# A change to a kernel

A Trainium2 kernel in raw Bass. Each change is traced through the code before it is run; then its result is given, and at the end why.

## The reference

~~~python
import numpy as np
import jax
import jax.numpy as jnp
def _softmax(x, axis=-1):
    return jax.nn.softmax(x, axis=axis)
def _gelu(x):
    return jax.nn.gelu(x, approximate=True)
def _silu(x):
    return jax.nn.silu(x)
def _sigmoid(x):
    return jax.nn.sigmoid(x)
def _layernorm(x, axis=-1, eps=1e-05):
    m = jnp.mean(x, axis=axis, keepdims=True)
    v = jnp.var(x, axis=axis, keepdims=True)
    return (x - m) / jnp.sqrt(v + eps)
def _scatter_add(tgt, idx, src, axis=0):
    return tgt.at[idx].add(src)
def _segment_sum(src, seg, n):
    return jax.ops.segment_sum(src, seg, n)
kernel_name = 'mk_cond_resid_d1_seqx_r2_4806c4'
def setup_inputs(seed: int=0):
    np.random.seed(seed)
    _w = jnp.asarray
    def _rec_inputs():
        import jax
        import jax.numpy as jnp
        _rk = jax.random.key(seed)
        x = 0.000341 + 1 * jax.random.normal(jax.random.fold_in(_rk, 1), (4, 1024, 512), jnp.float32)
        _lenS = 1024 - jax.random.randint(jax.random.fold_in(_rk, 7), (4,), 0, max(1, 1024 // 4) + 1, jnp.int32)
        _lenS2 = 1024 - jax.random.randint(jax.random.fold_in(_rk, 8), (4,), 0, max(1, 1024 // 4) + 1, jnp.int32)
        cond_512 = -0.003599 + 1.01223 * jax.random.normal(jax.random.fold_in(_rk, 11), (4, 256), jnp.float32)
        return (x, cond_512)
    x, cond_512 = _rec_inputs()
    def _L0_cond_setup():
        import jax, jax.numpy as jnp
        import numpy as np
        B, L, D = (8, 1024, 512)
        key = jax.random.key(seed)
        k0, k1, k2, k3 = jax.random.split(key, 4)
        hidden0 = jax.random.normal(k0, (B, D // 2), dtype=jnp.float32)
        hidden1 = jax.random.normal(k1, (B, D // 2), dtype=jnp.float32)
        x = jax.random.normal(k2, (B, L, D), dtype=jnp.float32)
        W = jax.random.normal(k3, (3 * D, D), dtype=jnp.float32) * (1.0 / np.sqrt(3 * D))
        b = jnp.zeros((D,), dtype=jnp.float32)
        return {'hidden0': hidden0, 'hidden1': hidden1, 'x': x, 'W': W, 'b': b}
    _L0_cond_all = _L0_cond_setup()
    _L0_cond_in = {k: v for k, v in _L0_cond_all.items() if k in ('W', 'b')}
    del _L0_cond_all
    return {'x': x, 'cond_512': cond_512, 'L0_cond_W': _L0_cond_in['W'], 'L0_cond_b': _L0_cond_in['b']}
def reference(x, cond_512, L0_cond_W, L0_cond_b):
    import jax
    import jax.numpy as jnp
    def _L0_cond_ref(hidden0, hidden1, x, W, b):
        import jax, jax.numpy as jnp
        import numpy as np
        B, L, D = (8, 1024, 512)
        hidden = jnp.concatenate([hidden0, hidden1], axis=-1)
        x_mean = jnp.mean(x, axis=1, keepdims=True)
        ones_L = jnp.ones((1, L, 1), dtype=x.dtype)
        fused = jnp.concatenate([x, x_mean * ones_L, hidden[:, None, :] * ones_L], axis=-1)
        relation = jax.nn.relu(jnp.einsum('bld,do->blo', fused, W) + b)
        return relation
    x = x + _L0_cond_ref(cond_512, cond_512, x, L0_cond_W, L0_cond_b)
    return x
_drawn_inputs = setup_inputs
def setup_inputs(seed=0):
    import zlib
    import numpy as np
    out = dict(_drawn_inputs(seed))
    spreads = {'L0_cond_b': (0.0, 0.1)}
    factors = {}
    for name, (base, spread) in spreads.items():
        noise = np.random.default_rng([zlib.crc32(name.encode()), seed]).standard_normal(out[name].shape)
        drawn = base * np.exp(spread * noise) if base else spread * noise
        out[name] = jnp.asarray(drawn.astype(out[name].dtype))
    for name, factor in factors.items():
        out[name] = (out[name] * factor).astype(out[name].dtype)
    return out
~~~

## The kernel

This version passes the check below.

~~~python
from contextlib import ExitStack
import concourse.bass as bass
from concourse import mybir
F32 = mybir.dt.float32
F32R = mybir.dt.float32r
BF16 = mybir.dt.bfloat16
ALU = mybir.AluOpType
ACT = mybir.ActivationFunctionType
P = 128
Q = 32
NQ = P // Q
NL = 512
HL = NL // 2
LB = NL // Q
XT_BANKS = 2
Y_BANKS = 4
SLOTS = 4
RING = 4
WARM = 12
def build(nc, x, cond, w, bvec, out):
    B, L, D = x.shape
    C = cond.shape[1]
    NK = D // P
    H = L // NL
    G = B * H
    CK = C // P
    EW = C // NQ
    LAST = G - 1
    assert D == NK * P and D == NQ * NK * Q and H == 2 and w.shape == (3 * D, D) and 2 * C == D
    assert NK % XT_BANKS == 0 and NK == Y_BANKS == RING
    pieces = [(0, l, HL, k) for l in (0, HL) for k in range(NK)]
    pieces += [(g, 0, NL, k) for g in range(1, G) for k in range(NK)]
    def pieces_to(g):
        return NK * g + NK * (g > 0 if isinstance(g, int) else 1)
    tiles = [(g, 0, NL, t) for g in range(LAST) for t in range(NK)]
    tiles += [(LAST, l, HL, t) for l in (0, HL) for t in range(NK)]
    def steps_of_x(n):
        g = tiles[n][0]
        return 2 if g == 0 else 1 if g + 3 < G else 0
    xv = x.rearrange("b (h lb lm) (j e) -> (b h) j lm lb e", h=H, lm=Q, j=NQ)
    ov = out.rearrange("b (h lb lm) (j e) -> (b h) j lm lb e", h=H, lm=Q, j=NQ)
    wv = w[0:2 * D, :].rearrange("(s j k m) o -> s j m k o", s=2, j=NQ, m=Q)
    w3v = w[2 * D:3 * D, :].rearrange("(r j k m) o -> r j m k o", r=2, j=NQ, m=Q)
    def by_tile(rows):
        return rows.rearrange("p (j t m) -> p t j m", j=NQ, t=NK)
    def as_tiles(rows):
        return rows.rearrange("p t (j m) -> p t j m", j=NQ)
    with ExitStack() as ctx:
        def sb(name, shape, dt=F32):
            return ctx.enter_context(nc.sbuf_tensor(name, shape, dt))
        def psum(name, shape):
            return ctx.enter_context(nc.psum_tensor(name, shape, F32))
        def sem(name):
            return ctx.enter_context(nc.semaphore(name))
        xa = sb("xa", [P, G, LB, P])
        w1 = sb("w1", [P, NK, D])
        w2 = sb("w2", [P, NK, D])
        w3 = sb("w3", [P, 2, CK, D])
        w3sum = sb("w3sum", [P, CK, NK, P])
        w2x = sb("w2x", [P, NK, NK, P])
        ones = sb("ones", [P, 1])
        w1h = sb("w1h", [P, NK, NK, P], F32R)
        w1l = sb("w1l", [P, NK, NK, P], F32R)
        xh = sb("xh", [P, SLOTS, NK, NL], F32R)
        xl = sb("xl", [P, SLOTS, NK, NL], F32R)
        relu_t = sb("relu_t", [P, RING, NL])
        back = sb("back", [P, RING, LB, Q])
        cond_a = sb("cond_a", [P, EW])
        cond_t = sb("cond_t", [P, CK, Q])
        b_a = sb("b_a", [P, P])
        b_t = sb("b_t", [P, NK, Q])
        xsum = sb("xsum", [P, H + 1, NK])
        bsum = sb("bsum", [P, NK])
        const_bias = sb("const_bias", [P, NK, B])
        bias = sb("bias", [P, NK])
        warm = sb("warm", [P, NL], BF16)
        act_warm = sb("act_warm", [P, 1])
        ps_xt = psum("ps_xt", [P, XT_BANKS, NL])
        ps_y = psum("ps_y", [P, Y_BANKS, NL])
        ps_b = psum("ps_b", [P, NL])
        ps_const = ps_b[:, 0:NK * B].rearrange("p (k b) -> p k b", k=NK)
        ps_mean = ps_b[:, NK * B:NK * B + NK]
        x0_landed = [sem(f"x0_landed{h}") for h in range(2)]
        x_landed = [sem(f"x_landed{h}") for h in range(H)]
        w1_landed = [sem(f"w1_landed{k}") for k in range(2)]
        w2_landed, w3_landed, small_landed = sem("w2_landed"), sem("w3_landed"), sem("small_landed")
        stored = sem("stored")
        warm_zeroed, small_zeroed, ones_set = sem("warm_zeroed"), sem("small_zeroed"), sem("ones_set")
        w1h_ready, w1l_ready, w3_added = sem("w1h_ready"), sem("w1l_ready"), sem("w3_added")
        small_turned, const_summed, const_ready = sem("small_turned"), sem("const_summed"), sem("const_ready")
        halves_summed, bsum_ready = sem("halves_summed"), sem("bsum_ready")
        w2x_ready, w2x_paired, w2x_summed = sem("w2x_ready"), sem("w2x_paired"), sem("w2x_summed")
        mean_done, bias_ready = sem("mean_done"), sem("bias_ready")
        xt_ready, xh_ready, xl_ready = sem("xt_ready"), sem("xh_ready"), sem("xl_ready")
        y_ready, relu_done = sem("y_ready"), sem("relu_done")
        turned_back, added = sem("turned_back"), sem("added")
        def load_x0(eng, half):
            lbs = slice(half * LB // 2, (half + 1) * LB // 2)
            for j in range(NQ):
                eng.dma_start(xa[Q * j:Q * j + Q, 0, lbs], xv[0, j, :, lbs]).then_inc(x0_landed[half], 16)
        def load_w1(eng, half):
            ks = slice(half * NK // 2, (half + 1) * NK // 2)
            for j in range(NQ):
                eng.dma_start(w1[Q * j:Q * j + Q, ks], wv[0, j, :, ks]).then_inc(w1_landed[half], 16)
        block = ctx.enter_context(nc.Block())
        @block.sync
        def _(sp):
            def load_x(g, h):
                for j in range(NQ):
                    sp.dma_start(xa[Q * j:Q * j + Q, g], xv[g, j]).then_inc(x_landed[h], 16)
            load_x0(sp, 0)
            load_w1(sp, 1)
            load_x0(sp, 1)
            load_x(1, 1)
            for j in range(NQ):
                sp.dma_start(w2[Q * j:Q * j + Q], wv[1, j]).then_inc(w2_landed, 16)
            for j in range(NQ):
                for r in range(2):
                    sp.dma_start(w3[Q * j:Q * j + Q, r], w3v[r, j]).then_inc(w3_landed, 16)
            load_x(2, 0)
            sp.wait_ge(small_zeroed, 2)
            for j in range(NQ):
                sp.dma_start(cond_a[Q * j:Q * j + B, :], cond[:, EW * j:EW * j + EW]).then_inc(small_landed, 16)
                sp.dma_start(b_a[Q * j:Q * j + 1, :],
                             bvec[P * j:P * j + P].rearrange("(a e) -> a e", a=1)).then_inc(small_landed, 16)
            with sp.Fori(1, B - 1) as b:
                sp.wait_ge(x_landed[1], 16 * NQ * b)
                load_x(H * b + 1, 1)
                sp.wait_ge(x_landed[0], 16 * NQ * b)
                load_x(H * b + 2, 0)
            sp.wait_ge(x_landed[1], 16 * NQ * (B - 1))
            load_x(LAST, 1)
            with sp.Fori(0, LAST) as g:
                sp.wait_ge(added, NK * g + NK)
                for j in range(NQ):
                    sp.dma_start(ov[g, j], xa[Q * j:Q * j + Q, g]).then_inc(stored, 16)
            for half in range(2):
                sp.wait_ge(added, NK * (LAST + half + 1))
                lbs = slice(half * LB // 2, (half + 1) * LB // 2)
                for j in range(NQ):
                    sp.dma_start(ov[LAST, j, :, lbs], xa[Q * j:Q * j + Q, LAST, lbs]).then_inc(stored, 16)
            sp.wait_ge(stored, 16 * NQ * (G + 1))
        @block.gpsimd
        def _(pool):
            nc.gpsimd.memset(warm[:], 0.0).then_inc(warm_zeroed, 1)
            nc.gpsimd.memset(cond_a[:], 0.0).then_inc(small_zeroed, 1)
            nc.gpsimd.memset(b_a[:], 0.0).then_inc(small_zeroed, 1)
            nc.gpsimd.memset(ones[:], 1.0).then_inc(ones_set, 1)
            for k in range(NK):
                pool.wait_ge(w1_landed[k // 2], 16 * NQ)
                pool.wait_ge(w1h_ready, k + 1)
                nc.gpsimd.tensor_tensor(as_tiles(w1l[:, k]), by_tile(w1[:, k]), as_tiles(w1h[:, k]),
                                        ALU.subtract).then_inc(w1l_ready, 1)
            pool.wait_ge(xh_ready, pieces_to(1))
            nc.gpsimd.tensor_tensor(xsum[:, 0], xsum[:, 0], xsum[:, 1], ALU.add).then_inc(halves_summed, 1)
            def batch_sum(b):
                if not isinstance(b, int):
                    pool.wait_ge(w2x_ready, NK * b)
                pool.wait_ge(xh_ready, pieces_to(H * b + H))
                if isinstance(b, int):
                    pool.wait_ge(halves_summed, 1)
                nc.gpsimd.tensor_tensor(bsum[:], xsum[:, 0], xsum[:, 2], ALU.add).then_inc(bsum_ready, 1)
            def mean_terms(b):
                for n in range(2):
                    pool.wait_ge(w2x_ready, NK * b + 2 * n + 2)
                    nc.gpsimd.tensor_tensor(w2x[:, 2 * n], w2x[:, 2 * n], w2x[:, 2 * n + 1], ALU.add
                                            ).then_inc(w2x_paired, 1)
                pool.wait_ge(w2x_paired, 2 * b)
                nc.gpsimd.tensor_tensor(w2x[:, 0], w2x[:, 0], w2x[:, 2], ALU.add).then_inc(w2x_summed, 1)
            def residual(g, t, n, lbs=slice(0, LB)):
                pool.wait_ge(turned_back, n)
                rows = xa[:, g, lbs, Q * t:Q * t + Q]
                nc.gpsimd.tensor_tensor(rows, rows, back[:, t % RING, 0:lbs.stop - lbs.start], ALU.add).then_inc(added, 1)
            batch_sum(0)
            pool.wait_ge(w3_landed, 16 * NQ * 2)
            for k in range(CK):
                nc.gpsimd.tensor_tensor(as_tiles(w3sum[:, k]), by_tile(w3[:, 0, k]), by_tile(w3[:, 1, k]),
                                        ALU.add).then_inc(w3_added, 1)
            with pool.Fori(0, B - 1) as b:
                for t in range(NK):
                    residual(H * b, t, NK * H * b + t + 1)
                batch_sum(b + 1)
                mean_terms(b + 1)
                for t in range(NK):
                    residual(H * b + 1, t, NK * H * b + NK + t + 1)
            for n, (g, l, nl, t) in enumerate(tiles):
                if g >= G - H:
                    residual(g, t, n + 1, slice(l // Q, (l + nl) // Q))
        @block.scalar
        def _(act):
            load_w1(act, 0)
            act.wait_ge(ones_set, 1)
            nc.scalar.activation(act_warm[:], ones[:], ACT.Relu)
            def w1_high(k):
                act.wait_ge(w1_landed[k // 2], 16 * NQ)
                nc.scalar.activation(as_tiles(w1h[:, k]), by_tile(w1[:, k]), ACT.Copy).then_inc(w1h_ready, 1)
            def x_high(n):
                g, l, nl, k = pieces[n]
                part = 2 if g % H else l // HL
                act.wait_ge(xt_ready, n + 1)
                nc.scalar.activation(xh[:, g % SLOTS, k, l:l + nl], ps_xt[:, n % XT_BANKS, 0:nl], ACT.Copy,
                                     accum_out=xsum[:, part, k:k + 1]).then_inc(xh_ready, 1)
            def mean_rows(b):
                if b > 0:
                    act.wait_ge(mean_done, b)
                act.wait_ge(bsum_ready, b + 1)
                for k in range(NK):
                    nc.scalar.activation(as_tiles(w2x[:, k]), by_tile(w2[:, k]), ACT.Copy,
                                         scale=bsum[:, k:k + 1]).then_inc(w2x_ready, 1)
            def relu(n):
                g, l, nl, t = tiles[n]
                act.wait_ge(y_ready, n + 1)
                if n >= RING:
                    act.wait_ge(turned_back, n + 1 - RING)
                nc.scalar.activation(relu_t[:, t, 0:nl], ps_y[:, t, 0:nl] if l == 0 else ps_y[:, t, l:l + nl],
                                     ACT.Relu, bias=bias[:, t:t + 1]).then_inc(relu_done, 1)
            for n in range(NK):
                x_high(n)
                if n % 2:
                    w1_high(n // 2)
            w1_high(2)
            w1_high(3)
            for n in range(NK, pieces_to(H)):
                x_high(n)
            act.wait_ge(w2_landed, 16 * NQ)
            mean_rows(0)
            n_x = pieces_to(H)
            for n, (g, l, nl, t) in enumerate(tiles):
                if n % (H * NK) == 0 and l == 0:
                    act.wait_ge(bias_ready, g // H + 1)
                relu(n)
                for _n in range(steps_of_x(n)):
                    x_high(n_x)
                    n_x += 1
                    g_next = pieces[n_x - 1][0]
                    if n_x == pieces_to(g_next + 1) and g_next % H == H - 1:
                        mean_rows(g_next // H)
        @block.vector
        def _(dve):
            def turn_x(n):
                g, l, nl, k = pieces[n]
                if k == 0:
                    if g == 0:
                        dve.wait_ge(x0_landed[l // HL], 16 * NQ)
                    else:
                        dve.wait_ge(x_landed[g % H], 16 * NQ * ((g + 1) // H))
                if n >= XT_BANKS:
                    dve.wait_ge(xl_ready, n + 1 - XT_BANKS)
                nc.vector.transpose(ps_xt[:, n % XT_BANKS, 0:nl],
                                    xa[:, g, l // Q:(l + nl) // Q, Q * k:Q * k + Q]).then_inc(xt_ready, 1)
            def x_low(n):
                g, l, nl, k = pieces[n]
                dve.wait_ge(xh_ready, n + 1)
                nc.vector.tensor_tensor(xl[:, g % SLOTS, k, l:l + nl], ps_xt[:, n % XT_BANKS, 0:nl],
                                        xh[:, g % SLOTS, k, l:l + nl], ALU.subtract).then_inc(xl_ready, 1)
            def turn_back(n):
                g, l, nl, t = tiles[n]
                dve.wait_ge(relu_done, n + 1)
                if n >= RING:
                    dve.wait_ge(added, n + 1 - RING)
                nc.vector.transpose(back[:, t, 0:nl // Q], relu_t[:, t, 0:nl].rearrange("p (lb om) -> p lb om", om=Q)
                                    ).then_inc(turned_back, 1)
            def sum_bias(b):
                dve.wait_ge(mean_done, b + 1)
                nc.vector.scalar_tensor_tensor(out=bias[:], in0=ps_mean, scalar=1.0 / L, in1=const_bias[:, :, b],
                                               op0=ALU.mult, op1=ALU.add).then_inc(bias_ready, 1)
            turn_x(0)
            for n in range(pieces_to(H)):
                if n + 1 < pieces_to(H):
                    turn_x(n + 1)
                x_low(n)
            dve.wait_ge(small_landed, 16 * NQ * 2)
            nc.vector.transpose(cond_t[:], cond_a[:].rearrange("p (k b) -> p k b", b=Q)).then_inc(small_turned, 1)
            nc.vector.transpose(b_t[:], b_a[:].rearrange("p (k b) -> p k b", b=Q)).then_inc(small_turned, 1)
            dve.wait_ge(const_summed, 1)
            dve.wait_ge(small_turned, 2)
            nc.vector.tensor_tensor(const_bias[:], ps_const, b_t[:, :, 0:1].to_broadcast([P, NK, B]),
                                    ALU.add).then_inc(const_ready, 1)
            dve.wait_ge(const_ready, 1)
            sum_bias(0)
            n_x = pieces_to(H)
            turn_x(n_x)
            for n, (g, l, nl, t) in enumerate(tiles):
                turn_back(n)
                if n % (H * NK) == H * NK - 1 and g // H + 1 < B:
                    sum_bias(g // H + 1)
                for _n in range(steps_of_x(n)):
                    if n_x + 1 < len(pieces):
                        turn_x(n_x + 1)
                    x_low(n_x)
                    n_x += 1
        @block.tensor
        def _(pe):
            pe.wait_ge(warm_zeroed, 1)
            for _n in range(WARM):
                nc.tensor.matmul(ps_b[:], warm[:, 0:P], warm[:], start=True, stop=True)
            def mm(t, ls, lhs, rhs, start=False, stop=False):
                return nc.tensor.matmul(ps_y[:, t, ls], lhs, rhs, start=start, stop=stop, skip_group_check=True)
            def product(slot, k, t, ls=slice(0, NL)):
                mm(t, ls, w1h[:, k, t], xh[:, slot, k, ls], start=(k == 0))
                mm(t, ls, w1h[:, k, t], xl[:, slot, k, ls])
                return mm(t, ls, w1l[:, k, t], xh[:, slot, k, ls], stop=(k == NK - 1))
            def group(g, slot):
                for t in range(NK):
                    pe.wait_ge(relu_done, NK * g + t + 1 - Y_BANKS)
                    for k in range(NK):
                        if t == 0:
                            pe.wait_ge(xl_ready, pieces_to(g) + k + 1)
                        last = product(slot, k, t)
                    last.then_inc(y_ready, 1)
            def mean_bias(terms):
                for t in range(NK):
                    for k in range(terms):
                        last = nc.tensor.matmul(ps_mean[:, t:t + 1], w2x[:, k, t], ones[:],
                                                start=(k == 0), stop=(k == terms - 1))
                last.then_inc(mean_done, 1)
            for half in range(2):
                ls = slice(half * HL, (half + 1) * HL)
                for k in range(NK):
                    pe.wait_ge(xl_ready, NK * half + k + 1)
                    if half == 0:
                        pe.wait_ge(w1h_ready, k + 1)
                    for t in range(NK):
                        mm(t, ls, w1h[:, k, t], xh[:, 0, k, ls], start=(k == 0))
                        mm(t, ls, w1h[:, k, t], xl[:, 0, k, ls])
                for k in range(NK):
                    if half == 0:
                        pe.wait_ge(w1l_ready, k + 1)
                    for t in range(NK):
                        last = mm(t, ls, w1l[:, k, t], xh[:, 0, k, ls], stop=(k == NK - 1))
                        if half == 1 and k == NK - 1:
                            last.then_inc(y_ready, 1)
            pe.wait_ge(small_turned, 1)
            pe.wait_ge(w3_added, CK)
            for t in range(NK):
                for k in range(CK):
                    last = nc.tensor.matmul(ps_const[:, t], w3sum[:, k, t], cond_t[:, k, 0:B], start=(k == 0), stop=(k == CK - 1))
            last.then_inc(const_summed, 1)
            pe.wait_ge(const_ready, 1)
            pe.wait_ge(w2x_ready, NK)
            mean_bias(NK)
            with pe.Fori(0, B - 1) as b:
                group(H * b + 1, (H * b + 1) % SLOTS)
                pe.wait_ge(bias_ready, b + 1)
                pe.wait_ge(w2x_summed, b + 1)
                mean_bias(1)
                group(H * b + 2, (H * b + 2) % SLOTS)
            for n, (g, l, nl, t) in enumerate(tiles):
                if g == LAST:
                    pe.wait_ge(relu_done, n + 1 - Y_BANKS)
                    for k in range(NK):
                        if n == NK * LAST:
                            pe.wait_ge(xl_ready, pieces_to(g) + k + 1)
                        last = product(g % SLOTS, k, t, slice(l, l + nl))
                    last.then_inc(y_ready, 1)
_INS = ['x', 'cond_512', 'L0_cond_W', 'L0_cond_b']
_OUTS = [((4, 1024, 512), 'float32')]
def kernel(**inputs):
    import numpy as _np
    import concourse.bacc as _bacc
    from concourse import mybir as _mybir
    from concourse.bass_utils import run_bass_kernel_spmd as _run
    nc = _bacc.Bacc("TRN2", target_bir_lowering=False, num_devices=1)
    arrays, args = {}, []
    for name in _INS:
        a = _np.ascontiguousarray(inputs[name])
        arrays[f"in_{name}_dram"] = a
        args.append(nc.dram_tensor(f"in_{name}_dram", a.shape, _mybir.dt.from_np(a.dtype), kind="ExternalInput").ap())
    for i, (shape, dtype) in enumerate(_OUTS):
        dt = _mybir.dt.from_np(_np.dtype(dtype))
        args.append(nc.dram_tensor(f"out_{i}_dram", shape, dt, kind="ExternalOutput").ap())
    build(nc, *args)
    r = _run(nc, [arrays], core_ids=[0])
    return r.results[0]["out_0_dram"]
~~~

## The check

Each version is built for the chip and then run in the instruction-level simulator with its race detector on. The run must end, and the outputs must be finite and agree with the reference within bounds. A version can fail by a data race, a semaphore race, a deadlock, NaN or inf, wrong values, a read of memory that it has not written, or a refusal by the build. The simulator fills memory that was never written with NaN and refuses most reads of bytes that still belong to an earlier tile.

## Change 1, to the kernel above

~~~diff
--- before.py
+++ after.py
@@ -16,7 +16,7 @@
 Y_BANKS = 4
 SLOTS = 4
 RING = 4
-WARM = 12
+WARM = 14
 def build(nc, x, cond, w, bvec, out):
     B, L, D = x.shape
     C = cond.shape[1]
@@ -24,7 +24,6 @@
     H = L // NL
     G = B * H
     CK = C // P
-    EW = C // NQ
     LAST = G - 1
     assert D == NK * P and D == NQ * NK * Q and H == 2 and w.shape == (3 * D, D) and 2 * C == D
     assert NK % XT_BANKS == 0 and NK == Y_BANKS == RING
@@ -35,12 +34,15 @@
     tiles = [(g, 0, NL, t) for g in range(LAST) for t in range(NK)]
     tiles += [(LAST, l, HL, t) for l in (0, HL) for t in range(NK)]
     def steps_of_x(n):
-        g = tiles[n][0]
-        return 2 if g == 0 else 1 if g + 3 < G else 0
+        g, _l, _nl, t = tiles[n]
+        if g == 0:
+            return 2 if t < NK // 2 else 0
+        return 1 if g + SLOTS - 1 < G else 0
     xv = x.rearrange("b (h lb lm) (j e) -> (b h) j lm lb e", h=H, lm=Q, j=NQ)
     ov = out.rearrange("b (h lb lm) (j e) -> (b h) j lm lb e", h=H, lm=Q, j=NQ)
     wv = w[0:2 * D, :].rearrange("(s j k m) o -> s j m k o", s=2, j=NQ, m=Q)
-    w3v = w[2 * D:3 * D, :].rearrange("(r j k m) o -> r j m k o", r=2, j=NQ, m=Q)
+    w3v = w[2 * D:3 * D, :].rearrange("(r p k) o -> r p k o", r=2, k=CK)
+    cv = cond.rearrange("b (p k) -> p b k", k=CK)
     def by_tile(rows):
         return rows.rearrange("p (j t m) -> p t j m", j=NQ, t=NK)
     def as_tiles(rows):
@@ -56,52 +58,51 @@
         w1 = sb("w1", [P, NK, D])
         w2 = sb("w2", [P, NK, D])
         w3 = sb("w3", [P, 2, CK, D])
-        w3sum = sb("w3sum", [P, CK, NK, P])
-        w2x = sb("w2x", [P, NK, NK, P])
-        ones = sb("ones", [P, 1])
+        w3sum = sb("w3sum", [P, CK, D])
+        w2x = sb("w2x", [P, NK, D])
+        ones = sb("ones", [P, P])
         w1h = sb("w1h", [P, NK, NK, P], F32R)
         w1l = sb("w1l", [P, NK, NK, P], F32R)
         xh = sb("xh", [P, SLOTS, NK, NL], F32R)
         xl = sb("xl", [P, SLOTS, NK, NL], F32R)
         relu_t = sb("relu_t", [P, RING, NL])
         back = sb("back", [P, RING, LB, Q])
-        cond_a = sb("cond_a", [P, EW])
-        cond_t = sb("cond_t", [P, CK, Q])
-        b_a = sb("b_a", [P, P])
-        b_t = sb("b_t", [P, NK, Q])
+        cond_c = sb("cond_c", [P, B, CK])
+        cond_t = sb("cond_t", [P, CK, NQ, Q])
+        b_row = sb("b_row", [P, D])
         xsum = sb("xsum", [P, H + 1, NK])
         bsum = sb("bsum", [P, NK])
-        const_bias = sb("const_bias", [P, NK, B])
-        bias = sb("bias", [P, NK])
+        const_row = sb("const_row", [P, P])
+        bias_row = sb("bias_row", [P, P])
+        bias = sb("bias", [P, B, NK, Q])
         warm = sb("warm", [P, NL], BF16)
         act_warm = sb("act_warm", [P, 1])
         ps_xt = psum("ps_xt", [P, XT_BANKS, NL])
         ps_y = psum("ps_y", [P, Y_BANKS, NL])
-        ps_b = psum("ps_b", [P, NL])
-        ps_const = ps_b[:, 0:NK * B].rearrange("p (k b) -> p k b", k=NK)
-        ps_mean = ps_b[:, NK * B:NK * B + NK]
+        ps_b = psum("ps_b", [P, D])
         x0_landed = [sem(f"x0_landed{h}") for h in range(2)]
         x_landed = [sem(f"x_landed{h}") for h in range(H)]
         w1_landed = [sem(f"w1_landed{k}") for k in range(2)]
+        w1_q23_landed = [sem(f"w1_q23_landed{k}") for k in range(2)]
         w2_landed, w3_landed, small_landed = sem("w2_landed"), sem("w3_landed"), sem("small_landed")
         stored = sem("stored")
-        warm_zeroed, small_zeroed, ones_set = sem("warm_zeroed"), sem("small_zeroed"), sem("ones_set")
+        warm_zeroed, cond_zeroed, ones_set = sem("warm_zeroed"), sem("cond_zeroed"), sem("ones_set")
         w1h_ready, w1l_ready, w3_added = sem("w1h_ready"), sem("w1l_ready"), sem("w3_added")
-        small_turned, const_summed, const_ready = sem("small_turned"), sem("const_summed"), sem("const_ready")
+        cond_spread, const_summed, const_ready = sem("cond_spread"), sem("const_summed"), sem("const_ready")
         halves_summed, bsum_ready = sem("halves_summed"), sem("bsum_ready")
         w2x_ready, w2x_paired, w2x_summed = sem("w2x_ready"), sem("w2x_paired"), sem("w2x_summed")
-        mean_done, bias_ready = sem("mean_done"), sem("bias_ready")
+        mean_done, bias_summed, bias_ready = sem("mean_done"), sem("bias_summed"), sem("bias_ready")
         xt_ready, xh_ready, xl_ready = sem("xt_ready"), sem("xh_ready"), sem("xl_ready")
-        y_ready, relu_done = sem("y_ready"), sem("relu_done")
+        y_ready, y_saved, relu_done = sem("y_ready"), sem("y_saved"), sem("relu_done")
         turned_back, added = sem("turned_back"), sem("added")
         def load_x0(eng, half):
             lbs = slice(half * LB // 2, (half + 1) * LB // 2)
             for j in range(NQ):
                 eng.dma_start(xa[Q * j:Q * j + Q, 0, lbs], xv[0, j, :, lbs]).then_inc(x0_landed[half], 16)
-        def load_w1(eng, half):
+        def load_w1(eng, half, quadrants, landed):
             ks = slice(half * NK // 2, (half + 1) * NK // 2)
-            for j in range(NQ):
-                eng.dma_start(w1[Q * j:Q * j + Q, ks], wv[0, j, :, ks]).then_inc(w1_landed[half], 16)
+            for j in quadrants:
+                eng.dma_start(w1[Q * j:Q * j + Q, ks], wv[0, j, :, ks]).then_inc(landed[half], 16)
         block = ctx.enter_context(nc.Block())
         @block.sync
         def _(sp):
@@ -109,20 +110,16 @@
                 for j in range(NQ):
                     sp.dma_start(xa[Q * j:Q * j + Q, g], xv[g, j]).then_inc(x_landed[h], 16)
             load_x0(sp, 0)
-            load_w1(sp, 1)
+            load_w1(sp, 1, range(0, 2), w1_landed)
             load_x0(sp, 1)
             load_x(1, 1)
+            sp.dma_start(cond_c[:], cv).then_inc(small_landed, 16)
+            sp.dma_start(b_row[:], bvec.partition_broadcast(P)).then_inc(small_landed, 16)
             for j in range(NQ):
                 sp.dma_start(w2[Q * j:Q * j + Q], wv[1, j]).then_inc(w2_landed, 16)
-            for j in range(NQ):
-                for r in range(2):
-                    sp.dma_start(w3[Q * j:Q * j + Q, r], w3v[r, j]).then_inc(w3_landed, 16)
+            for r in range(2):
+                sp.dma_start(w3[:, r], w3v[r]).then_inc(w3_landed, 16)
             load_x(2, 0)
-            sp.wait_ge(small_zeroed, 2)
-            for j in range(NQ):
-                sp.dma_start(cond_a[Q * j:Q * j + B, :], cond[:, EW * j:EW * j + EW]).then_inc(small_landed, 16)
-                sp.dma_start(b_a[Q * j:Q * j + 1, :],
-                             bvec[P * j:P * j + P].rearrange("(a e) -> a e", a=1)).then_inc(small_landed, 16)
             with sp.Fori(1, B - 1) as b:
                 sp.wait_ge(x_landed[1], 16 * NQ * b)
                 load_x(H * b + 1, 1)
@@ -142,57 +139,53 @@
             sp.wait_ge(stored, 16 * NQ * (G + 1))
         @block.gpsimd
         def _(pool):
-            nc.gpsimd.memset(warm[:], 0.0).then_inc(warm_zeroed, 1)
-            nc.gpsimd.memset(cond_a[:], 0.0).then_inc(small_zeroed, 1)
-            nc.gpsimd.memset(b_a[:], 0.0).then_inc(small_zeroed, 1)
-            nc.gpsimd.memset(ones[:], 1.0).then_inc(ones_set, 1)
+            load_w1(pool, 0, range(2, NQ), w1_q23_landed)
+            load_w1(pool, 1, range(2, NQ), w1_q23_landed)
+            nc.gpsimd.memset(cond_t[:], 0.0).then_inc(cond_zeroed, 1)
             for k in range(NK):
-                pool.wait_ge(w1_landed[k // 2], 16 * NQ)
+                pool.wait_ge(w1_landed[k // 2], 16 * NQ // 2)
+                pool.wait_ge(w1_q23_landed[k // 2], 16 * NQ // 2)
                 pool.wait_ge(w1h_ready, k + 1)
                 nc.gpsimd.tensor_tensor(as_tiles(w1l[:, k]), by_tile(w1[:, k]), as_tiles(w1h[:, k]),
                                         ALU.subtract).then_inc(w1l_ready, 1)
-            pool.wait_ge(xh_ready, pieces_to(1))
-            nc.gpsimd.tensor_tensor(xsum[:, 0], xsum[:, 0], xsum[:, 1], ALU.add).then_inc(halves_summed, 1)
-            def batch_sum(b):
-                if not isinstance(b, int):
-                    pool.wait_ge(w2x_ready, NK * b)
-                pool.wait_ge(xh_ready, pieces_to(H * b + H))
-                if isinstance(b, int):
-                    pool.wait_ge(halves_summed, 1)
-                nc.gpsimd.tensor_tensor(bsum[:], xsum[:, 0], xsum[:, 2], ALU.add).then_inc(bsum_ready, 1)
             def mean_terms(b):
                 for n in range(2):
                     pool.wait_ge(w2x_ready, NK * b + 2 * n + 2)
                     nc.gpsimd.tensor_tensor(w2x[:, 2 * n], w2x[:, 2 * n], w2x[:, 2 * n + 1], ALU.add
                                             ).then_inc(w2x_paired, 1)
-                pool.wait_ge(w2x_paired, 2 * b)
+                pool.wait_ge(w2x_paired, 2 * b + 2)
                 nc.gpsimd.tensor_tensor(w2x[:, 0], w2x[:, 0], w2x[:, 2], ALU.add).then_inc(w2x_summed, 1)
             def residual(g, t, n, lbs=slice(0, LB)):
                 pool.wait_ge(turned_back, n)
                 rows = xa[:, g, lbs, Q * t:Q * t + Q]
                 nc.gpsimd.tensor_tensor(rows, rows, back[:, t % RING, 0:lbs.stop - lbs.start], ALU.add).then_inc(added, 1)
-            batch_sum(0)
-            pool.wait_ge(w3_landed, 16 * NQ * 2)
-            for k in range(CK):
-                nc.gpsimd.tensor_tensor(as_tiles(w3sum[:, k]), by_tile(w3[:, 0, k]), by_tile(w3[:, 1, k]),
-                                        ALU.add).then_inc(w3_added, 1)
-            with pool.Fori(0, B - 1) as b:
+            pool.wait_ge(small_landed, 16 * 2)
+            pool.wait_ge(cond_zeroed, 1)
+            for j in range(NQ):
+                nc.gpsimd.tensor_copy(cond_t[:, :, j, 0:B], cond_c[:].rearrange("p b k -> p k b")).then_inc(cond_spread, 1)
+            pool.wait_ge(w3_landed, 16 * 2)
+            nc.gpsimd.tensor_tensor(w3sum[:], w3[:, 0], w3[:, 1], ALU.add).then_inc(w3_added, 1)
+            mean_terms(0)
+            for t in range(NK):
+                residual(0, t, t + 1)
+            mean_terms(1)
+            with pool.Fori(1, B - 1) as b:
+                for t in range(NK):
+                    residual(H * b - 1, t, NK * (H * b - 1) + t + 1)
                 for t in range(NK):
                     residual(H * b, t, NK * H * b + t + 1)
-                batch_sum(b + 1)
                 mean_terms(b + 1)
-                for t in range(NK):
-                    residual(H * b + 1, t, NK * H * b + NK + t + 1)
             for n, (g, l, nl, t) in enumerate(tiles):
-                if g >= G - H:
+                if g >= G - H - 1:
                     residual(g, t, n + 1, slice(l // Q, (l + nl) // Q))
         @block.scalar
         def _(act):
-            load_w1(act, 0)
+            load_w1(act, 0, range(0, 2), w1_landed)
             act.wait_ge(ones_set, 1)
-            nc.scalar.activation(act_warm[:], ones[:], ACT.Relu)
+            nc.scalar.activation(act_warm[:], ones[:, 0:1], ACT.Relu)
             def w1_high(k):
-                act.wait_ge(w1_landed[k // 2], 16 * NQ)
+                act.wait_ge(w1_landed[k // 2], 16 * NQ // 2)
+                act.wait_ge(w1_q23_landed[k // 2], 16 * NQ // 2)
                 nc.scalar.activation(as_tiles(w1h[:, k]), by_tile(w1[:, k]), ACT.Copy).then_inc(w1h_ready, 1)
             def x_high(n):
                 g, l, nl, k = pieces[n]
@@ -200,31 +193,41 @@
                 act.wait_ge(xt_ready, n + 1)
                 nc.scalar.activation(xh[:, g % SLOTS, k, l:l + nl], ps_xt[:, n % XT_BANKS, 0:nl], ACT.Copy,
                                      accum_out=xsum[:, part, k:k + 1]).then_inc(xh_ready, 1)
+            def mean_row(k):
+                nc.scalar.activation(w2x[:, k], w2[:, k], ACT.Copy, scale=bsum[:, k:k + 1]).then_inc(w2x_ready, 1)
             def mean_rows(b):
-                if b > 0:
-                    act.wait_ge(mean_done, b)
+                act.wait_ge(mean_done, b)
                 act.wait_ge(bsum_ready, b + 1)
                 for k in range(NK):
-                    nc.scalar.activation(as_tiles(w2x[:, k]), by_tile(w2[:, k]), ACT.Copy,
-                                         scale=bsum[:, k:k + 1]).then_inc(w2x_ready, 1)
+                    mean_row(k)
+            def save(n):
+                act.wait_ge(y_ready, n + 1)
+                nc.scalar.activation(relu_t[:, n], ps_y[:, n], ACT.Copy).then_inc(y_saved, 1)
             def relu(n):
                 g, l, nl, t = tiles[n]
-                act.wait_ge(y_ready, n + 1)
-                if n >= RING:
+                products = ps_y[:, t, l:l + nl]
+                if g == 0:
+                    act.wait_ge(y_saved, n + 1)
+                    products = relu_t[:, t]
+                else:
+                    act.wait_ge(y_ready, n + 1)
                     act.wait_ge(turned_back, n + 1 - RING)
-                nc.scalar.activation(relu_t[:, t, 0:nl], ps_y[:, t, 0:nl] if l == 0 else ps_y[:, t, l:l + nl],
-                                     ACT.Relu, bias=bias[:, t:t + 1]).then_inc(relu_done, 1)
-            for n in range(NK):
-                x_high(n)
-                if n % 2:
-                    w1_high(n // 2)
-            w1_high(2)
-            w1_high(3)
+                nc.scalar.activation(relu_t[:, t, 0:nl], products, ACT.Relu,
+                                     bias=bias[:, g // H, t, g // H:g // H + 1]).then_inc(relu_done, 1)
+            mean_at = [NK + 1] + [NK * H * (b - 1) + NK - 1 for b in range(2, B)]
+            for k in range(NK):
+                x_high(k)
+                w1_high(k)
             for n in range(NK, pieces_to(H)):
                 x_high(n)
+            act.wait_ge(bsum_ready, 1)
             act.wait_ge(w2_landed, 16 * NQ)
-            mean_rows(0)
             n_x = pieces_to(H)
+            for k in range(NK):
+                x_high(n_x + k)
+                save(k)
+                mean_row(k)
+            n_x += NK
             for n, (g, l, nl, t) in enumerate(tiles):
                 if n % (H * NK) == 0 and l == 0:
                     act.wait_ge(bias_ready, g // H + 1)
@@ -232,9 +235,8 @@
                 for _n in range(steps_of_x(n)):
                     x_high(n_x)
                     n_x += 1
-                    g_next = pieces[n_x - 1][0]
-                    if n_x == pieces_to(g_next + 1) and g_next % H == H - 1:
-                        mean_rows(g_next // H)
+                if n in mean_at:
+                    mean_rows(mean_at.index(n) + 1)
         @block.vector
         def _(dve):
             def turn_x(n):
@@ -260,25 +262,44 @@
                     dve.wait_ge(added, n + 1 - RING)
                 nc.vector.transpose(back[:, t, 0:nl // Q], relu_t[:, t, 0:nl].rearrange("p (lb om) -> p lb om", om=Q)
                                     ).then_inc(turned_back, 1)
+            def batch_sum(b):
+                if b == 0:
+                    nc.vector.tensor_tensor(xsum[:, 0], xsum[:, 0], xsum[:, 1], ALU.add).then_inc(halves_summed, 1)
+                    dve.wait_ge(halves_summed, 1)
+                else:
+                    dve.wait_ge(w2x_ready, NK * b)
+                nc.vector.tensor_tensor(bsum[:], xsum[:, 0], xsum[:, 2], ALU.add).then_inc(bsum_ready, 1)
             def sum_bias(b):
                 dve.wait_ge(mean_done, b + 1)
-                nc.vector.scalar_tensor_tensor(out=bias[:], in0=ps_mean, scalar=1.0 / L, in1=const_bias[:, :, b],
-                                               op0=ALU.mult, op1=ALU.add).then_inc(bias_ready, 1)
+                for j in range(NQ):
+                    rows, cols = slice(Q * j, Q * j + Q), slice(P * j, P * j + P)
+                    nc.vector.scalar_tensor_tensor(out=bias_row[rows], in0=ps_b[rows, cols], scalar=1.0 / L, in1=const_row[rows],
+                                                   op0=ALU.mult, op1=ALU.add).then_inc(bias_summed, 1)
+                dve.wait_ge(bias_summed, NQ * (b + 1))
+                nc.vector.transpose(bias[:, b], bias_row[:].rearrange("p (t b) -> p t b", b=Q)).then_inc(bias_ready, 1)
+            def turn_and_split(first, end):
+                for n in range(first, end):
+                    early = n + 1 < end and pieces[n + 1][3] > 0
+                    if early:
+                        turn_x(n + 1)
+                    x_low(n)
+                    if n + 1 < end and not early:
+                        turn_x(n + 1)
+            nc.vector.memset(warm[:], 0.0).then_inc(warm_zeroed, 1)
+            nc.vector.memset(ones[:], 1.0).then_inc(ones_set, 1)
             turn_x(0)
-            for n in range(pieces_to(H)):
-                if n + 1 < pieces_to(H):
-                    turn_x(n + 1)
-                x_low(n)
-            dve.wait_ge(small_landed, 16 * NQ * 2)
-            nc.vector.transpose(cond_t[:], cond_a[:].rearrange("p (k b) -> p k b", b=Q)).then_inc(small_turned, 1)
-            nc.vector.transpose(b_t[:], b_a[:].rearrange("p (k b) -> p k b", b=Q)).then_inc(small_turned, 1)
+            turn_and_split(0, pieces_to(H))
+            batch_sum(0)
+            turn_x(pieces_to(H))
+            turn_and_split(pieces_to(H), pieces_to(H + 1))
             dve.wait_ge(const_summed, 1)
-            dve.wait_ge(small_turned, 2)
-            nc.vector.tensor_tensor(const_bias[:], ps_const, b_t[:, :, 0:1].to_broadcast([P, NK, B]),
-                                    ALU.add).then_inc(const_ready, 1)
-            dve.wait_ge(const_ready, 1)
+            dve.wait_ge(small_landed, 16 * 2)
+            for j in range(NQ):
+                rows, cols = slice(Q * j, Q * j + Q), slice(P * j, P * j + P)
+                nc.vector.tensor_tensor(const_row[rows], ps_b[rows, cols], b_row[rows, cols], ALU.add).then_inc(const_ready, 1)
+            n_x = pieces_to(H + 1)
+            dve.wait_ge(const_ready, NQ)
             sum_bias(0)
-            n_x = pieces_to(H)
             turn_x(n_x)
             for n, (g, l, nl, t) in enumerate(tiles):
                 turn_back(n)
@@ -289,6 +310,9 @@
                         turn_x(n_x + 1)
                     x_low(n_x)
                     n_x += 1
+                    g_next = pieces[n_x - 1][0]
+                    if n_x == pieces_to(g_next + 1) and g_next % H == H - 1:
+                        batch_sum(g_next // H)
         @block.tensor
         def _(pe):
             pe.wait_ge(warm_zeroed, 1)
@@ -300,20 +324,15 @@
                 mm(t, ls, w1h[:, k, t], xh[:, slot, k, ls], start=(k == 0))
                 mm(t, ls, w1h[:, k, t], xl[:, slot, k, ls])
                 return mm(t, ls, w1l[:, k, t], xh[:, slot, k, ls], stop=(k == NK - 1))
-            def group(g, slot):
-                for t in range(NK):
-                    pe.wait_ge(relu_done, NK * g + t + 1 - Y_BANKS)
-                    for k in range(NK):
-                        if t == 0:
-                            pe.wait_ge(xl_ready, pieces_to(g) + k + 1)
-                        last = product(slot, k, t)
-                    last.then_inc(y_ready, 1)
-            def mean_bias(terms):
-                for t in range(NK):
-                    for k in range(terms):
-                        last = nc.tensor.matmul(ps_mean[:, t:t + 1], w2x[:, k, t], ones[:],
-                                                start=(k == 0), stop=(k == terms - 1))
-                last.then_inc(mean_done, 1)
+            def tile(g, slot, t):
+                for k in range(NK):
+                    if t == 0:
+                        pe.wait_ge(xl_ready, pieces_to(g) + k + 1)
+                    last = product(slot, k, t)
+                last.then_inc(y_ready, 1)
+            def mean_bias(b):
+                pe.wait_ge(w2x_summed, b + 1)
+                nc.tensor.matmul(ps_b[:], ones[:], w2x[:, 0], start=True, stop=True).then_inc(mean_done, 1)
             for half in range(2):
                 ls = slice(half * HL, (half + 1) * HL)
                 for k in range(NK):
@@ -321,30 +340,39 @@
                     if half == 0:
                         pe.wait_ge(w1h_ready, k + 1)
                     for t in range(NK):
-                        mm(t, ls, w1h[:, k, t], xh[:, 0, k, ls], start=(k == 0))
+                        mm(t, ls, w1h[:, k, t], xh[:, 0, k, ls], start=(half == 0 and k == 0))
                         mm(t, ls, w1h[:, k, t], xl[:, 0, k, ls])
+            for t in range(NK):
                 for k in range(NK):
-                    if half == 0:
+                    if t == 0:
                         pe.wait_ge(w1l_ready, k + 1)
-                    for t in range(NK):
-                        last = mm(t, ls, w1l[:, k, t], xh[:, 0, k, ls], stop=(k == NK - 1))
-                        if half == 1 and k == NK - 1:
-                            last.then_inc(y_ready, 1)
-            pe.wait_ge(small_turned, 1)
-            pe.wait_ge(w3_added, CK)
+                    last = mm(t, slice(0, NL), w1l[:, k, t], xh[:, 0, k], stop=(k == NK - 1))
+                last.then_inc(y_ready, 1)
+            pe.wait_ge(cond_spread, NQ)
+            pe.wait_ge(w3_added, 1)
+            for k in range(CK):
+                last = nc.tensor.matmul(ps_b[:], cond_t[:, k].rearrange("p j b -> p (j b)"), w3sum[:, k],
+                                        start=(k == 0), stop=(k == CK - 1))
+            last.then_inc(const_summed, 1)
             for t in range(NK):
-                for k in range(CK):
-                    last = nc.tensor.matmul(ps_const[:, t], w3sum[:, k, t], cond_t[:, k, 0:B], start=(k == 0), stop=(k == CK - 1))
-            last.then_inc(const_summed, 1)
-            pe.wait_ge(const_ready, 1)
-            pe.wait_ge(w2x_ready, NK)
-            mean_bias(NK)
-            with pe.Fori(0, B - 1) as b:
-                group(H * b + 1, (H * b + 1) % SLOTS)
-                pe.wait_ge(bias_ready, b + 1)
-                pe.wait_ge(w2x_summed, b + 1)
-                mean_bias(1)
-                group(H * b + 2, (H * b + 2) % SLOTS)
+                pe.wait_ge(y_saved, t + 1)
+                tile(1, 1, t)
+                if t == 1:
+                    pe.wait_ge(const_ready, NQ)
+                    mean_bias(0)
+            def even_group(b):
+                for t in range(NK):
+                    pe.wait_ge(relu_done, NK * (H * b - 1) + t + 1)
+                    tile(H * b, (H * b) % SLOTS, t)
+                    if t == 2:
+                        pe.wait_ge(bias_ready, b)
+                        mean_bias(b)
+            with pe.Fori(1, B - 1) as b:
+                even_group(b)
+                for t in range(NK):
+                    pe.wait_ge(relu_done, NK * H * b + t + 1)
+                    tile(H * b + 1, (H * b + 1) % SLOTS, t)
+            even_group(B - 1)
             for n, (g, l, nl, t) in enumerate(tiles):
                 if g == LAST:
                     pe.wait_ge(relu_done, n + 1 - Y_BANKS)
~~~

### Trace

1. The hunks in order.
   - WARM goes from 12 to 14, and EW goes.
   - steps_of_x gives 2 pieces only for t<2 of group 0.
   - w3v and cv are re-laid as "(r p k)".
   - Buffers: ones is [P,P]; cond_c, b_row, const_row and bias_row are new; bias becomes [P,B,NK,Q]; ps_b is used whole.
   - Semaphores: w1_q23_landed, cond_zeroed, cond_spread, y_saved and bias_summed are new.
   - SP: w1 half 1 quadrants 0-1 only, and new small loads.
   - Pool: loads w1 quadrants 2-3; batch_sum leaves; mean_terms and residual are reordered.
   - ACT: save, relu from relu_t, mean_at.
   - DVE: memsets, batch_sum, quadrant-wise sum_bias, turn_and_split.
   - PE: one start per bank in group 0, new const and mean products, even_group.

2. Counts. B=4, NK=4, H=2, G=8; pieces: 8+7·4=36; tiles: 28+8=36. The ACT prelude runs pieces 0-11, then 12-15. The loop gives 4 in group 0 (tiles 0 and 1) and 4 each in groups 1-4, so 16+20=36. DVE does turn_and_split(0,12), (12,16), then the same 20. The counts agree.

3. SBUF in bytes per partition.
   - Large: xa 65536; w1, w2, w3 24576; w3sum 4096; w2x 8192; w1h, w1l 16384; xh, xl 65536; relu_t, back 16384. Sum 200704.
   - Small: ones 512, cond_c 32, cond_t 1024, b_row 2048, const_row and bias_row 1024, bias 2048, warm 1024, xsum and bsum 64, act_warm 4. Sum 7780.
   - Total 208484 against about 208 KiB. It fits.

4. w1 loads. Half 0 quadrants 0-1 come from ACT, half 1 quadrants 0-1 from SP, both halves' quadrants 2-3 from Pool: 2 DMAs, 32 per semaphore. Both readers wait 16*NQ//2 = 32 on both semaphores, which is the full count. Closed.

5. PSUM flags in group 0. Does half 1 add onto stale data without a start? `start=(half == 0 and k == 0)` clears the bits of the whole 2 KiB bank, as the Trainium skill's PSUM page states, so the first matmul on columns 256-511 overwrites. The w1l products then add over all 512 columns, after xl_ready 8. Closed.

6. Bias layout. Row 32j+i of ps_b holds batch i (cond_t columns "(j b)", zeros past B, written after the memset's cond_zeroed). bias_row keeps columns 128j.. on quadrant j. The 32x32 transpose gives bias[32j+m,b,t,i] = row i, column 128j+32t+m, and relu takes column g//H. The rows of w3 (p·2+k) match cv. Each quadrant-wise DVE operation has one PSUM input and operands on one quadrant. ps_b is overwritten by mean_bias(0) only after const_ready 4, and later only after bias_ready b. Values come out right.

7. relu_t and ps_y. save(n) copies ps_y[:, n] after y_ready n+1; PE waits y_saved t+1 before tile(1,1,t). The in-place relu waits y_saved. For g≥1, turned_back n-3 guards relu_t. Closed.

8. Deadlock.
   - First trip: the PE needs cond_spread, w3_added, then w2x_summed 1, fed by mean_row in the prelude, whose only producers are y_ready 1-4 and bsum_ready 1. DVE stops at mean_done 1, which PE reaches after tile(1,1,1), needing y_saved 2.
   - Middle: even_group(1) at t=2 needs relu_done 7 and w2x_summed 2; ACT issues mean_rows(1) at n=5, before relu(6). Pool's mean_terms(1) follows four residuals that need turned_back 1-4.
   - Last: mean_bias(3) needs mean_rows(3) at n=19; relu_done 23 comes before tile 24's bias_ready 4.
   - No cycle.

9. w2x reuse. mean_rows(b) waits mean_done b, which follows w2x_summed b and PE's read of w2x[:, 0]; Pool's reads of rows 1-3 lie before that. w2x_paired now waits 2b+2, covering both pair sums. bsum's overwrite waits w2x_ready 4b. Closed.

10. xsum. Group 2's x_high(12) writes xsum[:,0], but `act.wait_ge(bsum_ready, 1)` precedes it, so batch_sum(0) has read. What of the next batch? batch_sum(1) runs on DVE after x_low(19), at tile n=1, and reads xsum[:,0] and xsum[:,2]. The old ACT ran mean_rows, with its bsum_ready wait, immediately after the odd group's last x_high. Now mean_at = [5, 11, 19], so mean_rows(1) with `act.wait_ge(bsum_ready, b + 1)` comes at n=5. ACT at n=4 already runs x_high(20): g=4, l=0, part 0, so accum_out writes xsum[:, 0, 0:1].

11. Is that write ordered after batch_sum(1)'s read by another wait? ACT after x_high(19): relu(2) and relu(3) wait y_saved 3 and 4; relu(4) waits y_ready 5 and turned_back 1; x_high(20) waits xt_ready 21.
   - y_ready 5 comes from PE's tile(1,1,0), long before.
   - turned_back 1 comes from turn_back(0), ahead of batch_sum(1) on DVE.
   - xt_ready 21 comes from turn_x(20), which DVE issues before x_low(19) (`turn_x(n_x + 1)` then `x_low(n_x)` with n_x=19), hence also before batch_sum(1).
   None signals completion of the batch_sum(1) read. The Trainium skill's overview says the engines run in parallel and synchronize only through semaphores, so nothing orders the DVE read with the ACT write at xsum[:,0,0].

12. x_high(21) at n=5 waits xt_ready 22, from turn_x(21), which DVE issues after batch_sum(1) at tile 4; that word is better placed. Batches 2 and 3: group 5 ends at n=11 and group 7 at n=19, exactly where mean_rows waits bsum_ready 3 and 4, so x_high(28) at n=12 is covered. Only batch 1's first column is exposed.

13. Weighing. Layout, space, flags and waits elsewhere close. The remaining fault is an unordered pair on xsum[:,0,0]: batch_sum(1) read on DVE against accum_out of x_high(20) on ACT. By likely timing, three relus stand between x_high(19) and the write, so the numbers would probably stay right; a detector that follows semaphore order should still object. The forecast is a data race, with a pass possible only if the detector judges by actual time.

Verdict before the run: it fails with a data race (chance of passing: 17 in 100).

### Result

The version failed with a data race.

~~~text
RaceCondition: Single-core race (core 0)
WRITE(xsum) without proper synchronization with prior op READ(xsum) which is DVE instruction #57, but this WRITE is only synchronized with DVE instructions through #55.
Prior Instruction I-793 : DVE TensorTensor wait:S[w2x_ready]>=4 out=[dt.float32@bsum_set:[[4, 128], [1, 4]]] in=[dt.float32@xsum_set:[[12, 128], [1, 4]], dt.float32@xsum_set+8:[[12, 128], [1, 4]]] op=AluOpType.add  update:S[bsum_ready]++1
Current Instruction I-536 : ACT Activation wait:S[xt_ready]>=21 out=[dt.float32r@xh_set:[[8192, 128], [1, 512]], dt.float32@xsum_set:[[12, 128], [1, 1]]] in=[dt.float32@ps_xt_set:[[1024, 128], [1, 512]], 0, 1, 0] func=ActivationFunctionType.Copy  update:S[xh_ready]++1
~~~

## Trying a fix

Steps 10 and 11 found this. I-793, waiting `w2x_ready` >= 4, is `batch_sum(1)`, DVE #57; I-536, waiting `xt_ready` >= 21, is `x_high(20)`, ordered only through #55. A repair can put `bsum_ready` 2 ahead of that write; `x_high` can state it for every later even group.

~~~diff
--- before.py
+++ after.py
@@ -191,4 +191,6 @@
                 g, l, nl, k = pieces[n]
                 part = 2 if g % H else l // HL
+                if g > 0 and g % H == 0 and k == 0:
+                    act.wait_ge(bsum_ready, g // H)
                 act.wait_ge(xt_ready, n + 1)
                 nc.scalar.activation(xh[:, g % SLOTS, k, l:l + nl], ps_xt[:, n % XT_BANKS, 0:nl], ACT.Copy,
~~~

Group 4 now waits for bsum_ready 2, so the sum's read is complete before xsum[:, 0, 0:1] is overwritten. Groups 2 and 6 ask for counts already waited for. The new risk is a deadlock, but batch_sum(1) needs only xh_ready 20, relu_done 2 and w2x_ready 4, all supplied before ACT reaches tile 4. No space is added. A later fault hidden by the stop remains possible, though the later buffer and semaphore orders recount cleanly. Chance of passing: 88 in 100.

The patched version passed the check.

The run confirms that the wait closes the race and brings no deadlock; the patched version was not run on a chip. It cures the fault. `x_high(20)` can now stall behind `batch_sum(1)`, an overlap given up; a wait in the ACT loop at n=4 would also serve.

The forecast's "needs only" is false: DVE also passes `mean_done` 1, and `turn_x(20)` waits `x_landed[0]` at 128. Neither needs ACT past tile 4.

## Why change 1 failed

The rule is step 11's: engines synchronize only through semaphores, as the Trainium skill's overview says, so a signal sent before a read cannot show that the read is done. Before the change, `mean_rows(1)` and its `bsum_ready` wait came right after the odd group's last `x_high`.

On a chip, a wrong mean could therefore be summed if DVE lagged three relus behind; this was not run.

The trace in hindsight. The forecast was right, and steps 10 and 11 decided it. Two statements are false. Step 1 gives `cv` the layout "(r p k)" where the code has "b (p k)". Step 8 calls `y_ready` 1-4 and `bsum_ready` 1 the only producers for the prelude's `mean_row`, which also stands behind `w2_landed` and `xt_ready` 13-16; no deadlock follows from that.

The counts hold: 36 pieces and 36 tiles, 208484 bytes, and three relus between `x_high(19)` and the write. Step 13's doubt whether the detector follows semaphore order or actual time is settled by the message. The patched version passed with one guarded wait added, which supports what steps 3 to 9 conclude.

To carry over. When a wait is moved later on an engine, list the writes it used to precede, and check that each reused accumulator slot is still ordered after its last reader; a signal issued before that reader on the other engine does not order it.
